# A change to a kernel

A Trainium2 kernel in raw Bass. Each change is traced through the code before it is run; then its result is given, and at the end why.

## The inputs

From the reference program:

~~~python
kernel_name = 'mk_prb_d1_jaxref_r8_866db7'
~~~

The reference program's inputs, by name, type and shape:

~~~text
L0_attn_x: float32 [8, 512, 128]
L0_attn_w_qkv: float32 [128, 3072]
L0_attn_w_out: float32 [1024, 128]
L0_attn_b_out: float32 [128]
L0_attn_logit_scale: float32 [16, 1, 1]
L0_ffn_Wqkv: float32 [6, 128, 3072]
L0_ffn_q_scale: float32 [6, 64]
L0_ffn_k_scale: float32 [6, 64]
L0_ffn_Wo: float32 [6, 1024, 128]
L0_ffn_ln_g: float32 [6, 128]
L0_ffn_ln_b: float32 [6, 128]
L0_ffn_W1: float32 [6, 128, 682]
L0_ffn_b1: float32 [6, 682]
L0_ffn_W2: float32 [6, 341, 128]
L0_ffn_b2: float32 [6, 128]
~~~

## The kernel

This version passes the check below. Parts that the changes do not touch are left out, as marked.

~~~python
from contextlib import ExitStack
import numpy as np
import concourse.bass as bass
from concourse import mybir
P = 128
ALU = mybir.AluOpType
ACT = mybir.ActivationFunctionType
F32 = mybir.dt.float32
I32 = mybir.dt.int32
BF16 = mybir.dt.bfloat16
X = mybir.AxisListType.X
DIM = 128
H, DH = 16, 64
PAIRS = H // 2
INNER = H * DH
WIN = 32
KEYS = 2 * WIN
CST = 3 * 128 + KEYS
SEQ = 512
NU = SEQ // P
NW = P // WIN
QK_SCALE = 8.0
MAX_LOG_SCALE = float(np.log(1.0 / 0.01))
NORM_FLOOR = 1e-24
EPS = 1e-5
FH = int(DIM * 4 * 2 / 3)
CH = [P, P, FH - 2 * P]
NC = len(CH)
ONES_ROW = 96
NEG = -1e30
ROOT_CONSTS = (3.0, 12.0, 768.0)
ROOT_SCALE = 8192.0
RS = 11
RS_POOL = 12
STEPS = PAIRS * NU
NB_ = 8
FOLD = {(0, 3): 0, (1, 0): 1, (1, 2): 2, (1, 3): 3}
class Turn:
    def __init__(self, l, b, c, v, first=False, last=False):
        self.l, self.b, self.c, self.v, self.first, self.last = l, b, c, v, first, last
        self.static = isinstance(b, int)
        self.t = l * (NB_ * NU) + b * NU + c
        self.f1, self.f2 = l * NB_ + b - 1, l * NB_ + b - 2
        self.ahead = v if not self.static or b < NB_ - 1 else 1 - v
    def has(self, k):
        if not self.static:
            return True
        n = self.b * NU + self.c + k
        return (not self.first or n >= 0) and (not self.last or n < NB_ * NU)
    def ffn(self, d):
        if not self.static:
            return True
        return (not self.first or self.b >= d) and (not self.last or self.b - d < NB_)
    def first_batch(self):
        return self.static and self.b == 0
    def finishes(self):
        return self.last and not (self.static and self.b < 2)
    def turn_of(self, b, c):
        return self.static and self.b == b and self.c == c
    def batch(self, d):
        return (self.b + d) % NB_ if self.static else self.b + d
def build(nc, x_in, consts, a_logit, a_bout, a_wqk, a_wv, a_wo, l_wqk, l_wv, l_wo, l_scale, l_w1, l_w2, l_small, out, xd, accd, vd):
    NB = x_in.shape[0]
    L = l_w1.shape[0]
    NBLK = NB * NU
    assert NB == NB_ and L % 2 == 0
    x_dram = x_in.rearrange("b (k p) d -> p (b k) d", p=P)
    out_dram = out.rearrange("b (k p) d -> b p k d", p=P)
    with ExitStack() as ctx:
        def sb(name, shape, dt=F32):
            return ctx.enter_context(nc.sbuf_tensor(name, shape, dt))
        credits = {}
        def sem(name, credit=0):
            s = ctx.enter_context(nc.semaphore(name))
            credits[name] = (s, credit)
            return s
        def at(name, n):
            return n + credits[name][1]
        x = sb("x", [P, NBLK * DIM])
        acc = sb("acc", [P, NBLK * DIM])
# ... lines 81 to 87 left out
        sq = sb("sq", [P, 2 * INNER])
# ... lines 89 to 96 left out
        wm = sb("wm", [P, 4 * INNER])
        wv = sb("wv", [P, PAIRS, DIM])
        wo = sb("wo", [P, PAIRS, DIM])
        cst = sb("cst", [P, CST])
        tab = sb("tab", [P, 2, NU, 2, DH])
# ... lines 102 to 110 left out
        rt = sb("rt", [P, 2 * H])
# ... lines 112 to 114 left out
        sc = sb("sc", [P, H])
        boutb = sb("boutb", [P, DIM])
        st = sb("st", [P, NU, 6])
        agg = sb("agg", [P, NU, 2])
        mv = sb("mv", [P, NBLK, 2])
        av = sb("av", [P, NBLK])
        rstd = sb("rstd", [P, NBLK])
        artmp = sb("artmp", [P, NBLK])
        ass = sb("ass", [P, NU * 4])
        arn = sb("arn", [P, NU * 4])
        art = sb("art", [P, NU * 4])
# ... lines 126 to 128 left out
        fhalf = sb("fhalf", [P, NU])
        frn = sb("frn", [P, NU])
        frt = sb("frt", [P, NU])
        xsh = sb("xsh", [P, NU, DIM])
# ... lines 133 to 137 left out
        fh = sb("fh", [P, NC, SEQ])
# ... lines 139 to 141 left out
        wqkL = (wm[:, 0:2 * INNER], acc[:, 0:2 * INNER])
        mhL = tuple(a[:, 2 * INNER:4 * INNER].rearrange("p (h d) -> p h d", h=H) for a in (wm, acc))
        wqkA = wqkL[0].rearrange("p (a c) -> p a c", a=PAIRS)
        eA = t12[:].rearrange("p (j s k) -> p j s k", j=NU, s=2)
        pTA = kpad[:].rearrange("p h c -> p (h c)")[:, 0:4 * NU * SEQ].rearrange("p (v s k q) -> p v s k q", v=2, s=2, k=SEQ // WIN)
        qkA = qn[:].rearrange("p (v u c) -> p v u c", v=2, u=NU)
        qTA, kTA = (qk[:].rearrange("p (i v c) -> p i v c", i=2, v=2)[:, i] for i in range(2))
# ... lines 149 to 151 left out
        ones = pT[:].rearrange("p n h q -> p (n h q)")[:, SEQ:2 * SEQ]
        rdenA = pT[:].rearrange("p n h q -> p (n h q)")[:, 0:SEQ]
        rB = pn[:, SEQ:2 * SEQ]
        vrep = (y[:], wm[:, 2 * INNER:4 * INNER].rearrange("p (k d) -> p k d", k=SEQ // WIN))
        oTA = es[:].rearrange("p (v c) -> p v c", v=2)
        xnn = pn[:, 0:SEQ]
        fnt = xnT[:]
        fg = qk[:, 0:SEQ]
        fxn = qk[:, 3 * SEQ:4 * SEQ]
        ps = ctx.enter_context(nc.psum_tensor("ps", [P, 8 * 512], F32))
        def bank(n, w=1):
            return ps[:, 512 * n:512 * (n + w)]
        pool0, pool1, pool2, pool3 = bank(0, 2), bank(2, 2), bank(4, 2), bank(6, 2)
        ps_x = bank(1)
        ps_q, ps_k, ps_v, ps_w = bank(4), bank(5), bank(6), bank(7)
        ps_heads = bank(4, 4).rearrange("p (g c) -> p g c", g=NW)
        ps_o = ps[:, 0:DIM]
        s_ld = sem("s_ld")
        s_wa = sem("s_wa")
        s_wq = sem("s_wq")
        s_wvo = sem("s_wvo")
        s_w1 = sem("s_w1")
        s_w2 = sem("s_w2")
        s_xd = sem("s_xd")
        s_accd = sem("s_accd")
        s_accr = sem("s_accr")
        s_wqs = sem("s_wqs")
        s_avg = sem("s_avg")
        s_mask = sem("s_mask")
        s_row = sem("s_row")
        s_zero = sem("s_zero")
        s_sc = sem("s_sc")
        s_m = sem("s_m")
        s_msb = sem("s_msb")
        s_tab = sem("s_tab")
        s_rs = sem("s_rs")
        l_fl = sem("l_fl")
        l_gs = sem("l_gs")
        l_rs = sem("l_rs")
        a_st = sem("a_st")
        a_mv = sem("a_mv")
        a_mvc = sem("a_mvc", 1)
        a_xn = sem("a_xn")
        a_xcp = sem("a_xcp", 1)
        a_xt = sem("a_xt")
# ... lines 197 to 206 left out
        a_dev = sem("a_dev")
# ... lines 208 to 217 left out
        a_e = sem("a_e")
# ... lines 219 to 223 left out
        a_y = sem("a_y")
# ... lines 225 to 262 left out
        f_zero = sem("f_zero")
# ... lines 264 to 280 left out
        def keys(odd, u):
            rows = slice(odd * DH, (odd + 1) * DH)
            return (kpad[rows].rearrange("p (a s) c -> p a s c", s=2)[:, :, odd, WIN + u * P:WIN + (u + 1) * P],
                    pool2[rows].rearrange("p (h c) -> p h c", h=PAIRS))
        def layers(eng, turn):
            def layer(l, v, first=False, last=False):
                for b in range(-1 if first else 0, 2):
                    for c in range(NU):
                        turn(Turn(l, b, c, v, first, last))
                with eng.Fori(2, NB - 1) as b:
                    for c in range(NU):
                        turn(Turn(l, b, c, v, first, last))
                for b in range(NB - 1, NB + 2 if last else NB):
                    for c in range(NU):
                        turn(Turn(l, b, c, v, first, last))
            layer(0, 0, first=True)
            with eng.Fori(0, L // 2 - 1) as pair:
                layer(pair * 2 + 1, 1)
                layer(pair * 2 + 2, 0)
            layer(L - 1, 1, last=True)
        def periods(b, first, last):
            for a in range(-2 if first else 0, PAIRS + 2 if last else PAIRS):
                yield a, b * PAIRS + a, lambda d, a=a: (not first or a + d >= 0) and (not last or a + d < PAIRS)
        def all_batches(eng, attend):
            attend(0, True, False)
            with eng.Fori(1, NB - 1) as b:
                attend(b, False, False)
            attend(NB - 1, False, True)
        def past(eng, s, n):
            if not (isinstance(n, int) and n <= 0):
                eng.wait_ge(s, n)
        def fold_part(s):
            if s.static and s.b == -1:
                return 0, 0, s.c
            if s.static and not s.last and (s.b, s.c) in FOLD:
                return s.l + 1, 1 - s.v, FOLD[s.b, s.c]
            return None
        def slot(h):
            return h % 2 * PAIRS + h // 2
        def heads(ap, n):
            return ap.rearrange("p (h d) -> p h d", h=n)
        def newton(pool, done, count, root, half, tmp, steps=range(RS_POOL), scaled=False):
            for step in steps:
                const = root_const[:, step // 4] if scaled else c15[:, 0:root.shape[-1]]
                to, a, b, op = ((tmp, root, root, ALU.mult), (tmp, tmp, half, ALU.mult),
                                (tmp, const, tmp, ALU.subtract), (root, root, tmp, ALU.mult))[step % 4]
                if step:
                    pool.wait_ge(done, count * RS_POOL + step)
                nc.gpsimd.tensor_tensor(to, a, b, op).then_inc(done, 1)
        def rsqrt(src, dst, tmp, calls, pre, const):
            steps = [0]
            def link(ins):
                steps[0] += 1
                ins.then_inc(s_rs, 1)
                if steps[0] < RS:
                    nc.vector.wait_ge(s_rs, calls * RS + steps[0])
            link(nc.vector.tensor_scalar(src[1], src[0], const, None, pre))
            v = src[1]
            link(nc.vector.tensor_scalar(dst.bitcast(I32), v.bitcast(I32), -0.5, float(0x5F3759DF), ALU.mult, ALU.add))
            for _ in range(3):
                link(nc.vector.scalar_tensor_tensor(out=tmp, in0=dst, scalar=-0.5, in1=dst, op0=ALU.mult, op1=ALU.mult))
                link(nc.vector.tensor_tensor(tmp, tmp, v, ALU.mult))
                link(nc.vector.scalar_tensor_tensor(out=dst, in0=tmp, scalar=1.5, in1=dst, op0=ALU.add, op1=ALU.mult))
        block = ctx.enter_context(nc.Block())
        @block.sync
        def _(sp):
            for s, credit in credits.values():
                if credit:
                    sp.sem_inc(s, credit)
            sp.dma_start(cst[:], consts[:, 0:CST]).then_inc(s_ld, 16)
            sp.dma_start(sc[:], a_logit.partition_broadcast(P)).then_inc(s_ld, 16)
            sp.dma_start(boutb[:], a_bout.partition_broadcast(P)).then_inc(s_ld, 16)
            sp.dma_start(tab[:].rearrange("p a b c d -> p (a b c d)"), consts[:, CST:]).then_inc(s_ld, 16)
            for b in range(NB):
                sp.dma_start(acc[:, b * SEQ:(b + 1) * SEQ].rearrange("p (k d) -> p k d", k=NU),
                             x_dram[:, b * NU:(b + 1) * NU, :]).then_inc(s_ld, 16)
            def layer_row(ap, l):
                return ap[bass.ds(l, 1)].rearrange("a p n -> (a p) n")
            def layer_projection(l, v):
                sp.dma_start(wqkL[v], layer_row(l_wqk, l)).then_inc(s_wq, 16)
            def layer_value_output(l):
                sp.dma_start(wv[:].rearrange("p h d -> p (h d)"), layer_row(l_wv, l)).then_inc(s_wvo, 16)
                sp.dma_start(wo[:].rearrange("p h d -> p (h d)"), layer_row(l_wo, l)).then_inc(s_wvo, 16)
            def layer_scales(l):
                sp.dma_start(qks[:].rearrange("p a d -> p (a d)"),
                             l_scale[bass.ds(l, 1)].rearrange("a n -> (a n)").partition_broadcast(P)).then_inc(s_wqs, 16)
            def layer_up(l):
                sp.dma_start(w1[:], layer_row(l_w1, l)).then_inc(s_w1, 16)
                sp.dma_start(sm[:], layer_row(l_small, l)).then_inc(s_w1, 16)
            def layer_down(l):
                sp.dma_start(w2[:].rearrange("p c d -> p (c d)"), layer_row(l_w2, l)).then_inc(s_w2, 16)
            def store_tokens(b):
                rows = x[:, bass.ds(b * SEQ, SEQ)].rearrange("p (k d) -> p k d", k=NU)
                to = xd[bass.ds(b, 1)].rearrange("a n d -> (a n) d")
                sp.dma_start(to[WIN:WIN + SEQ, 0:DH].rearrange("(k p) d -> p k d", p=P), rows[:, :, 0:DH]).then_inc(s_xd, 16)
                sp.dma_start(to[WIN + 1:WIN + SEQ + 1, DH:DIM].rearrange("(k p) d -> p k d", p=P),
                             rows[:, :, DH:DIM]).then_inc(s_xd, 16)
            sp.dma_start(wqkL[0], a_wqk).then_inc(s_wa, 16)
            sp.dma_start(wv[:].rearrange("p h d -> p (h d)"), a_wv).then_inc(s_wa, 16)
            sp.dma_start(wo[:].rearrange("p h d -> p (h d)"), a_wo).then_inc(s_wa, 16)
            layer_up(0)
            layer_down(0)
            layer_scales(0)
# ... lines 384 to 387 left out
            def store_sums(b):
                to, rows = accd[:, bass.ds(b * SEQ, SEQ)], acc[:, bass.ds(b * SEQ, SEQ)]
                sp.wait_ge(a_acc, (b + 1) * PAIRS)
                sp.dma_start(to, rows).then_inc(s_accd, 16)
# ... lines 392 to 414 left out
            sp.wait_ge(s_xd, 64 * NB)
            sp.wait_ge(f_zero, 1)
            def turn(s):
                c, t = s.c, s.t
                if s.turn_of(-1, 2):
                    store_sums(NB - 1)
                    layer_value_output(0)
                    sp.wait_ge(s_accd, 16 * NB)
                if s.has(4):
                    past(sp, l_y, t + 1)
                    rows = xd[bass.ds(s.batch(1), 1)].rearrange("a n d -> (a n) d")
                    sp.dma_start(xs[:, c], rows[WIN + c * P:WIN + (c + 1) * P]).then_inc(l_xs[c], 16)
                if c == 2 and s.ffn(2) and not s.finishes():
                    sp.wait_ge(s_xd, 32 * (2 * NB + s.f2 + 1))
                if s.has(3):
                    u = (c + 3) % NU
                    rows = xd[bass.ds(s.batch(c > 0), 1)].rearrange("a n d -> (a n) d")
                    sp.dma_start(xw[:, u], rows[u * P:(u + 1) * P]).then_inc(l_xw[u], 16)
                if s.turn_of(0, 0) and not s.last:
                    sp.wait_ge(s_m, (s.l + 1) * NU)
                    layer_value_output(s.l + 1)
                if s.turn_of(0, 3) and not s.last:
                    past(sp, l_pk, s.l * NBLK)
                    layer_projection(s.l + 1, 1 - s.v)
                    sp.wait_ge(s_tab, s.l + 1)
                    layer_scales(s.l + 1)
                if s.turn_of(1, 2) and not s.first:
                    sp.wait_ge(f_o, s.l * NB)
                    layer_down(s.l)
                if s.turn_of(1, 2) and s.last:
                    sp.wait_ge(l_o, s.l * NBLK)
                    sp.dma_start(wm[:], accd[:]).then_inc(s_accr, 16)
                if s.turn_of(NB - 1, 0) and not s.last:
# ... lines 448 to 468 left out
        def _(pool):
# ... lines 470 to 476 left out
            def copy_batch(b):
                pool.wait_ge(a_xn, b + 1)
                nc.gpsimd.tensor_copy(x[:, bass.ds(b * SEQ, SEQ)], xnn).then_inc(a_xcp, 1)
            def attend(b, first, last):
                for a, i, has in periods(b, first, last):
# ... lines 482 to 488 left out
                    if has(2):
# ... lines 490 to 497 left out
                        root = arn[:].rearrange("p (u c) -> p u c", u=NU)[:, :, 0:2]
                        pool.wait_ge(a_rs, (n + 1) * RS_POOL)
                        nc.gpsimd.tensor_tensor(root, root, sc[:, 2 * c:2 * c + 2].unsqueeze(1).to_broadcast([P, NU, 2]),
                                                ALU.mult).then_inc(a_sr, 1)
                        pool.wait_ge(a_sr, n + 1)
                        nc.gpsimd.tensor_tensor(heads(groups, NU * 4), heads(groups, NU * 4),
                                                arn[:].unsqueeze(2).to_broadcast([P, NU * 4, DH]), ALU.mult).then_inc(a_kn, 1)
                    if a == 5 and not last:
                        copy_batch(b + 1)
            copy_batch(0)
            all_batches(pool, attend)
            pool.wait_ge(a_acc, NB * PAIRS)
            nc.gpsimd.memset(kpad[:], 0.0).then_inc(s_zero, 1)
            def turn(s):
# ... lines 512 to 525 left out
                if c == 0 and s.ffn(1):
# ... lines 527 to 532 left out
                    pool.wait_ge(f_dv, n + 1)
                    pool.wait_ge(f_rs, (n + 1) * RS_POOL)
                    nc.gpsimd.tensor_tensor(heads(fnt, NU), heads(fnt, NU), frn[:].unsqueeze(2).to_broadcast([P, NU, DIM]),
                                            ALU.mult).then_inc(f_xn, 1)
            layers(pool, turn)
        @block.scalar
        def _(act):
            act.wait_ge(s_ld, 16 * (4 + NB))
            act.activation(mask[:], cst[:, P:P + KEYS].unsqueeze(1).to_broadcast([P, H // 2, KEYS]),
                           ACT.Copy).then_inc(s_mask, 1)
            act.activation(msel[:].rearrange("p a q -> p (a q)"), cst[:, P + KEYS:CST], ACT.Copy).then_inc(s_mask, 1)
            act.wait_ge(s_sc, 1)
            act.activation(sc[:], sc[:], ACT.Exp).then_inc(s_sc, 1)
            act.wait_ge(s_sc, 2)
            act.activation(sc[:], sc[:], ACT.Copy, scale=-1.0).then_inc(s_sc, 1)
            def copy_tokens(b):
                act.wait_ge(a_xt, b + 1)
                act.activation(xnT[:], ps_w, ACT.Copy).then_inc(a_xtsb, 1)
            def exponentials(a, n, j):
                t = n * NU + j
                act.wait_ge(a_mx, t + 1)
                past(act, a_T, t - 3)
                for h in range(2):
                    e = act.activation(eA[:, j, h], bank(j % 2 * 2 + h), ACT.Exp, bias=amx[:, j, h:h + 1], scale=-1.0,
                                       accum_out=aden[:, a % 2, j, h:h + 1])
                e.then_inc(a_e, 1)
            def attend(b, first, last):
                for a, i, has in periods(b, first, last):
# ... lines 561 to 578 left out
                    if has(1):
                        act.wait_ge(a_tq, i + 2)
                        act.activation(qTA[:, (a + 1) % 2], ps_q, ACT.Copy).then_inc(a_qT, 1)
                        act.wait_ge(a_tk, i + 2)
                        act.activation(kTA[:, (a + 1) % 2], ps_k, ACT.Copy).then_inc(a_kT, 1)
                    if has(-1):
                        n = i - 1
                        act.wait_ge(a_rb, n + 1)
                        past(act, a_ysb, n)
                        act.activation(rB, ps_v, ACT.Copy).then_inc(a_rB, 1)
                    if has(0):
                        exponentials(a, i, 1)
# ... lines 591 to 593 left out
            def copy_y(half, src):
                return act.activation(y[:].rearrange("p h (w q) -> p w h q", w=NW)[:, 2 * half:2 * half + 2],
                                      src.rearrange("p (w h q) -> p w h q", w=2, h=H), ACT.Copy)
            def gelu(n, c, layer):
                if c == 0:
                    act.wait_ge(f_bs, layer)
                act.wait_ge(f_u, n * NC + (c + 1))
                past(act, f_h, n * NC + c)
                act.activation(fg[0:CH[c], :], bank(7)[0:CH[c], :], ACT.Gelu,
                               bias=b1s[0:CH[c], NC + c:NC + c + 1]).then_inc(f_g, 1)
# ... lines 604 to 647 left out
            layers(act, turn)
        @block.vector
        def _(dve):
            dve.wait_ge(s_ld, 16 * (4 + NB))
            nc.vector.tensor_scalar(sc[:], sc[:], MAX_LOG_SCALE, None, ALU.min).then_inc(s_sc, 1)
            nc.vector.memset(xsh[0:1, 0, DH:DIM], 0.0).then_inc(f_zero, 1)
            nc.vector.memset(fh[DH:P, NC - 1], 0.0).then_inc(s_row, 1)
            dve.wait_ge(s_row, 1)
            nc.vector.memset(fh[ONES_ROW:ONES_ROW + 1, NC - 1], 1.0).then_inc(s_row, 1)
            dve.wait_ge(s_sc, 3)
            with dve.Fori(0, NB) as b:
                for u in range(NU):
                    if u == 0:
                        dve.wait_ge(a_mvc, at("a_mvc", b))
                    stat = nc.vector.bn_stats(st[:, u], acc[:, bass.ds(b * SEQ + u * P, P)])
                stat.then_inc(a_st, 1)
                dve.wait_ge(a_st, b + 1)
                nc.vector.memset(rt[:, 0:NU], 0.0)
                for u in range(NU):
                    stat = nc.vector.bn_aggr(agg[:, u], st[:, u])
                stat.then_inc(a_mv, 1)
                dve.wait_ge(a_mv, at("a_mv", b + 1))
                nc.vector.tensor_copy(mv[:, bass.ds(b * NU, NU)], agg[:]).then_inc(a_mvc, 1)
            dve.wait_ge(a_mvc, at("a_mvc", NB))
            rsqrt((mv[:, :, 1], av[:]), rstd[:], artmp[:], 0, ALU.add, EPS)
            dve.wait_ge(s_rs, RS)
            def normalize_tokens(b):
                tokens = acc[:, bass.ds(b * SEQ, SEQ)]
                dve.wait_ge(a_xcp, at("a_xcp", b))
                past(dve, a_xt, b)
                nc.vector.tensor_tensor(heads(xnn, NU), heads(tokens, NU),
                                        mv[:, bass.ds(b * NU, NU), 0:1].to_broadcast([P, NU, DIM]), ALU.subtract).then_inc(a_dev, 1)
                dve.wait_ge(a_dev, b + 1)
                nc.vector.tensor_tensor(heads(xnn, NU), heads(xnn, NU),
                                        rstd[:, bass.ds(b * NU, NU)].unsqueeze(2).to_broadcast([P, NU, DIM]),
                                        ALU.mult).then_inc(a_xn, 1)
                nc.vector.tensor_tensor(heads(tokens, NU), heads(tokens, NU), boutb[:].unsqueeze(1).to_broadcast([P, NU, DIM]),
                                        ALU.add).then_inc(a_b, 1)
            def smallest(n, j):
                dve.wait_ge(a_s, n * NU + j + 1)
                nc.vector.tensor_reduce(amx[:, j], bank(j % 2 * 2, 2).rearrange("p (s k) -> p s k", s=2), X,
                                        ALU.min).then_inc(a_mx, 1)
            def transpose_weights(a, n, j):
                dve.wait_ge(a_e, n * NU + j + 1)
                if j == 0:
                    past(dve, a_y, n - 1)
                nc.vector.transpose(pTA[:, a % 2, :, :, j * WIN:(j + 1) * WIN],
                                    eA[:, j].rearrange("p s (k c) -> p s k c", c=WIN)).then_inc(a_T, 1)
            def attend(b, first, last):
                for a, i, has in periods(b, first, last):
# ... lines 698 to 722 left out
                    if has(2):
# ... lines 724 to 730 left out
                        nc.vector.tensor_scalar(arn[:].bitcast(I32), ass[:].bitcast(I32), -0.5,
                                                float(0x5F3759DF - (1 << 22)), ALU.mult, ALU.add).then_inc(a_gs, 1)
                    if has(0):
                        smallest(i, 2)
                        transpose_weights(a, i, 1)
                    if a == 4 and not last:
                        normalize_tokens(b + 1)
                    if has(0):
                        smallest(i, 3)
                        transpose_weights(a, i, 2)
            normalize_tokens(0)
            all_batches(dve, attend)
            def scale_tables(l):
                dve.wait_ge(s_wqs, (l + 1) * 16)
                nc.vector.tensor_tensor(tabl[:, 0].rearrange("p b c d -> p b (c d)"), tab[:, 0].rearrange("p b c d -> p b (c d)"),
                                        qks[:].rearrange("p c d -> p (c d)").unsqueeze(1).to_broadcast([P, NU, 2 * DH]),
                                        ALU.mult)
                for lo, hi in ((0, DH // 2), (DH // 2, 0)):
                    t = nc.vector.tensor_tensor(tabl[:, 1, :, :, lo:lo + DH // 2], tab[:, 1, :, :, lo:lo + DH // 2],
                                                qks[:, :, hi:hi + DH // 2].unsqueeze(1).to_broadcast([P, NU, 2, DH // 2]),
                                                ALU.mult)
                t.then_inc(s_tab, 1)
                dve.wait_ge(s_tab, l + 1)
            def rotate(i, u, src, done):
                half = slice(i * INNER, (i + 1) * INNER)
                q3, t13, t23 = heads(src, H), heads(t1[:, half], H), heads(t2[:, half], H)
                nc.vector.tensor_tensor(t13, q3, tabl[:, 0, u, i].unsqueeze(1).to_broadcast([P, H, DH]), ALU.mult)
                for lo, hi in ((0, DH // 2), (DH // 2, 0)):
                    sine = nc.vector.tensor_tensor(
                        t23[:, :, lo:lo + DH // 2], q3[:, :, hi:hi + DH // 2],
                        tabl[:, 1, u, i, lo:lo + DH // 2].unsqueeze(1).to_broadcast([P, H, DH // 2]), ALU.mult)
                sine.then_inc(done, 1)
            def statistics(n):
                dve.wait_ge(f_ld, (n + 1) * 48)
                for k in range(NU):
                    stat = nc.vector.bn_stats(st[:, k], xsh[:, k])
                stat.then_inc(f_st, 1)
                dve.wait_ge(f_st, n + 1)
                nc.vector.memset(artmp[:, 0:NU], 0.0)
                for k in range(NU):
                    stat = nc.vector.bn_aggr(agg[:, k], st[:, k])
                stat.then_inc(f_mv, 1)
                dve.wait_ge(f_mv, n + 1)
                nc.vector.tensor_scalar(fhalf[:], agg[:, :, 1], EPS, 0.5, ALU.add, ALU.mult).then_inc(f_hv, 1)
                dve.wait_ge(f_hv, n + 1)
                nc.vector.tensor_scalar(frn[:].bitcast(I32), fhalf[:].bitcast(I32), -0.5, float(0x5F3759DF - (1 << 22)),
                                        ALU.mult, ALU.add).then_inc(f_gs, 1)
            def gate(n, c):
                dve.wait_ge(f_g, n * NC + (c + 1))
                if c == 0:
                    past(dve, f_o, n)
                nc.vector.scalar_tensor_tensor(out=fh[0:CH[c], c], in0=bank(6)[0:CH[c], :], scalar=b1s[0:CH[c], c:c + 1],
                                               in1=fg[0:CH[c], :], op0=ALU.add, op1=ALU.mult).then_inc(f_h, 1)
            def ffn_bias(l):
                dve.wait_ge(s_w1, (l + 1) * 32)
                past(dve, f_u, l * NB * NC)
                nc.vector.tensor_scalar(w1s[:], w1[:], sm[:, 0:1], None, ALU.mult).then_inc(f_w, 1)
                dve.wait_ge(f_b, l + 1)
                for half in range(2):
                    c0 = half * NC
                    nc.vector.tensor_tensor(b1s[:, c0:c0 + NC - 1], sm[:, 2 + c0:1 + c0 + NC], ps_x[:, c0:c0 + NC - 1], ALU.add)
                    last = nc.vector.tensor_tensor(b1s[0:CH[-1], c0 + NC - 1:c0 + NC], sm[0:CH[-1], 1 + c0 + NC:2 + c0 + NC],
                                                   ps_x[0:CH[-1], c0 + NC - 1:c0 + NC], ALU.add)
                last.then_inc(f_bs, 1)
                dve.wait_ge(f_bs, l + 1)
            def turn(s):
# ... lines 797 to 850 left out
                if s.has(3):
                    dve.wait_ge(l_rs, (t + 4) * RS_POOL)
                    dve.wait_ge(l_rotq, t + 4)
                    dve.wait_ge(l_rotk, t + 4)
                    past(dve, l_tk, t + 3)
                    nc.vector.tensor_tensor(heads(qn[:], 2 * H), heads(t1, 2 * H),
                                            rn[:].unsqueeze(2).to_broadcast([P, 2 * H, DH]), ALU.mult).then_inc(l_qn, 1)
            scale_tables(0)
            dve.wait_ge(s_avg, 3 + len(ROOT_CONSTS))
            layers(dve, turn)
        @block.tensor
        def _(pe):
            def fold(n, q):
                pe.wait_ge(s_wvo, (n + 1) * 32)
                for h in range(H):
                    to = slot(h)
                    if to // 4 == q:
                        rows = slice(h % 2 * DH, (h % 2 + 1) * DH)
                        m = nc.tensor.matmul(ps_x[:, to % 4 * DIM:(to % 4 + 1) * DIM], wv[rows, h // 2], wo[rows, h // 2],
                                             start=True, stop=True)
                m.then_inc(s_m, 1)
            def project(src, i, v, pool):
                for s in range(2):
                    m = nc.tensor.matmul(pool[:, s * 512:(s + 1) * 512], src,
                                         wqkL[v][:, i * INNER + s * 512:i * INNER + (s + 1) * 512], start=True, stop=True)
                return m
            def transposes(i, pool, src):
                for a in range(PAIRS):
                    t = nc.tensor.transpose(pool[:, a * P:(a + 1) * P], src[:, i * INNER + a * P:i * INNER + (a + 1) * P], ident)
                return t
            pe.wait_ge(s_ld, 16 * (4 + NB))
            pe.wait_ge(s_avg, 1)
            pe.wait_ge(s_mask, 2)
            pe.wait_ge(s_row, 2)
            pe.wait_ge(s_wa, 48)
            def transpose_tokens(b):
                pe.wait_ge(a_xn, b + 1)
                for u in range(NU):
                    t = nc.tensor.transpose(ps_w[:, u * P:(u + 1) * P], xnn[:, u * P:(u + 1) * P], ident)
                t.then_inc(a_xt, 1)
            def scores(a, i, j):
                t = i * NU + j
                if j == 0:
                    pe.wait_ge(a_qT, i + 1)
                    pe.wait_ge(a_kT, i + 1)
                past(pe, a_e, t - 1)
                for h in range(2):
                    rows = slice(h * DH, (h + 1) * DH)
                    m = nc.tensor.matmul(bank(j % 2 * 2 + h), qTA[rows, a % 2, j * P:(j + 1) * P], kTA[rows, a % 2],
                                         start=True, stop=True)
                m.then_inc(a_s, 1)
            def values_times(v, part):
                for k in range(part * 8, part * 8 + 8):
                    for h in range(2):
                        cols = slice(h * DH, (h + 1) * DH)
                        for g in range(NW):
                            rows = slice(g * WIN, (g + 1) * WIN)
                            m = nc.tensor.matmul(ps_heads[cols, g, 0:P], vrep[v][rows, k, cols], pTA[rows, v, h, k],
                                                 start=(k == 0), stop=(k == SEQ // WIN - 1), skip_group_check=True)
                return m
            def has(n0, d):
                return n0 is None or 0 <= n0 + d < NB * PAIRS
# ... lines 913 to 937 left out
            def attend_pair(m2, e, c, n0=None):
                i = m2 * 2 + e
                if has(n0, 1):
                    n = i + 1
                    pe.wait_ge(a_kn, n + 1)
                    for part, src, done in ((0, ps_q, a_tq), (1, ps_k, a_tk)):
# ... lines 944 to 947 left out
                        for u in range(NU):
                            m = nc.tensor.transpose(src[:, u * P:(u + 1) * P], qkA[:, 1 - e, u, part * P:(part + 1) * P], ident)
                        m.then_inc(done, 1)
                if has(n0, -1):
                    pe.wait_ge(a_rx, i)
                    if has(n0, 2):
                        pe.wait_ge(a_vsb, i + 3)
# ... lines 955 to 1002 left out
            def windows_times(u, pools):
                for new in range(2):
                    for w in range(NW):
                        rows = slice(w * WIN, (w + 1) * WIN)
                        m = nc.tensor.matmul(pools[w // 2][:, w % 2 * 512:(w % 2 + 1) * 512], (xs if new else xw)[rows, u],
                                             pT[rows, new].rearrange("p h q -> p (h q)"), start=(new == 0), stop=(new == 1),
                                             skip_group_check=True)
                return m
            def ffn_transpose(n):
                pe.wait_ge(f_xn, n + 1)
                past(pe, f_h, n * NC)
                for k in range(NU):
                    t = nc.tensor.transpose(bank(6)[:, k * P:(k + 1) * P], fnt[:, k * P:(k + 1) * P], ident)
                t.then_inc(f_xt, 1)
            def ffn_up(n, c):
                pe.wait_ge(f_T, n + 1)
                past(pe, f_x, n)
                past(pe, f_h, n * NC + c)
                for half in range(2):
                    m = nc.tensor.matmul(bank(6 + half)[0:CH[c], :],
                                         w1s[:, half * FH + c * P:half * FH + c * P + CH[c]], fxn, start=True, stop=True)
                m.then_inc(f_u, 1)
            def ffn_down(n):
                pe.wait_ge(f_h, (n + 1) * NC)
                for k in range(NU):
                    for c in range(NC):
                        rows = P if c < NC - 1 else ONES_ROW + 1
                        m = nc.tensor.matmul(bank(7)[:, k * DIM:(k + 1) * DIM], fh[0:rows, c, k * P:(k + 1) * P],
                                             w2[0:rows, c], start=(c == 0), stop=(c == NC - 1))
                m.then_inc(f_o, 1)
            def ffn_bias(l):
                pe.wait_ge(s_w1, (l + 1) * 32)
                for half in range(2):
                    for c in range(NC):
                        col = half * NC + c
                        m = nc.tensor.matmul(ps_x[0:CH[c], col:col + 1],
                                             w1[:, half * FH + c * P:half * FH + c * P + CH[c]], sm[:, 1:2], start=True, stop=True)
                m.then_inc(f_b, 1)
# ... lines 1041 to 1148 left out
                        past(pe, l_rk, t + 4)
                        past(pe, l_sqk, t + 4)
                    project(xT[:, c % 2], 1, s.ahead, pool1).then_inc(l_pk, 1)
            layers(pe, turn)
def constants():
    row = np.arange(P) % KEYS
    r = (row % WIN)[:, None]
    key = np.arange(KEYS)[None, :]
    first = (row >= WIN)[:, None]
    inside = (r <= key) & (key <= r + WIN) & (~first | (key >= WIN))
    mask = np.where(inside, 0.0, NEG)
    q = np.arange(P)[None, :]
    mine = q % WIN == r
    selects = [np.where(first, mine & (q < WIN), mine & (q >= WIN)), mine & ~first]
    half = np.arange(0, DH, 2, dtype=np.float32)
    inv_freq = (np.float32(1.0) / np.float32(10000.0) ** (half / np.float32(DH))).astype(np.float32)
    t = np.arange(SEQ, dtype=np.float32)
    freqs = t[:, None] * inv_freq[None, :]
    freqs = np.concatenate([freqs, freqs], -1)
    base = (half + np.float32(0.4 * DH)) / np.float32(1.4 * DH)
    scale = base[None, :] ** ((t - SEQ // 2) / np.float32(WIN // 2))[:, None]
    scale = np.concatenate([scale, scale], -1)
    sign = np.where(np.arange(DH) < DH // 2, -1.0, 1.0)
    cos, sin = np.cos(freqs), np.sin(freqs) * sign
    tables = np.stack([np.stack([cos * scale, cos / scale], 1), np.stack([sin * scale, sin / scale], 1)]) / ROOT_SCALE
    tables = tables.reshape(2, NU, P, 2, DH).transpose(2, 0, 1, 3, 4).reshape(P, -1)
    return np.ascontiguousarray(np.concatenate([np.eye(P), mask] + selects + [tables], 1).astype(np.float32))
def pairs_of_heads(w):
    lead = w.shape[:-2]
    n = w.shape[-1]
    w = w.reshape(*lead, PAIRS, P, n)
    return np.ascontiguousarray(np.moveaxis(w, -3, -2)).reshape(*lead, P, PAIRS * n)
def kernel(**inputs):
# ... lines 1182 to 1186 left out
    L = wqkv.shape[0]
# ... lines 1188 to 1216 left out
    aps = {k: nc.dram_tensor(f"in_{k}", v.shape, F32, kind="ExternalInput").ap() for k, v in arrays.items()}
    out = nc.dram_tensor("out_0_dram", x_in.shape, F32, kind="ExternalOutput").ap()
    xd = nc.dram_tensor("tokens_dram", [x_in.shape[0], WIN + SEQ + WIN, DIM], F32, kind="Internal").ap()
    accd = nc.dram_tensor("sums_dram", [P, x_in.shape[0] * SEQ], F32, kind="Internal").ap()
    vd = nc.dram_tensor("values_dram", [PAIRS, SEQ, DIM], F32, kind="Internal").ap()
# ... lines 1222 to 1225 left out
~~~

## The check

Each version is built for the chip and then run in the instruction-level simulator with its race detector on. The run must end, and the outputs must be finite and agree with the reference within bounds. A version can fail by a data race, a semaphore race, a deadlock, NaN or inf, wrong values, a read of memory that it has not written, or a refusal by the build. The simulator fills memory that was never written with NaN and refuses most reads of bytes that still belong to an earlier tile.

## Change 1, to the kernel above

~~~diff
--- before.py
+++ after.py
@@ -116,10 +116,7 @@
         boutb = sb("boutb", [P, DIM])
         st = sb("st", [P, NU, 6])
         agg = sb("agg", [P, NU, 2])
-        mv = sb("mv", [P, NBLK, 2])
-        av = sb("av", [P, NBLK])
-        rstd = sb("rstd", [P, NBLK])
-        artmp = sb("artmp", [P, NBLK])
+        gap = sb("gap", [P, NU])
         ass = sb("ass", [P, NU * 4])
         arn = sb("arn", [P, NU * 4])
         art = sb("art", [P, NU * 4])
@@ -142,6 +139,7 @@
         wqkL = (wm[:, 0:2 * INNER], acc[:, 0:2 * INNER])
         mhL = tuple(a[:, 2 * INNER:4 * INNER].rearrange("p (h d) -> p h d", h=H) for a in (wm, acc))
         wqkA = wqkL[0].rearrange("p (a c) -> p a c", a=PAIRS)
+        wv0, wo0 = sq[:, INNER:2 * INNER], fh[:, 0:2].rearrange("p c n -> p (c n)")
         eA = t12[:].rearrange("p (j s k) -> p j s k", j=NU, s=2)
         pTA = kpad[:].rearrange("p h c -> p (h c)")[:, 0:4 * NU * SEQ].rearrange("p (v s k q) -> p v s k q", v=2, s=2, k=SEQ // WIN)
         qkA = qn[:].rearrange("p (v u c) -> p v u c", v=2, u=NU)
@@ -167,6 +165,10 @@
         ps_heads = bank(4, 4).rearrange("p (g c) -> p g c", g=NW)
         ps_o = ps[:, 0:DIM]
         s_ld = sem("s_ld")
+        s_x0 = sem("s_x0")
+        s_x = sem("s_x")
+        s_wv0 = sem("s_wv0")
+        s_tb = sem("s_tb")
         s_wa = sem("s_wa")
         s_wq = sem("s_wq")
         s_wvo = sem("s_wvo")
@@ -184,13 +186,14 @@
         s_m = sem("s_m")
         s_msb = sem("s_msb")
         s_tab = sem("s_tab")
-        s_rs = sem("s_rs")
         l_fl = sem("l_fl")
         l_gs = sem("l_gs")
         l_rs = sem("l_rs")
         a_st = sem("a_st")
         a_mv = sem("a_mv")
-        a_mvc = sem("a_mvc", 1)
+        a_hv = sem("a_hv")
+        a_xg = sem("a_xg")
+        a_xr = sem("a_xr")
         a_xn = sem("a_xn")
         a_xcp = sem("a_xcp", 1)
         a_xt = sem("a_xt")
@@ -310,8 +313,6 @@
             if not (isinstance(n, int) and n <= 0):
                 eng.wait_ge(s, n)
         def fold_part(s):
-            if s.static and s.b == -1:
-                return 0, 0, s.c
             if s.static and not s.last and (s.b, s.c) in FOLD:
                 return s.l + 1, 1 - s.v, FOLD[s.b, s.c]
             return None
@@ -327,33 +328,25 @@
                 if step:
                     pool.wait_ge(done, count * RS_POOL + step)
                 nc.gpsimd.tensor_tensor(to, a, b, op).then_inc(done, 1)
-        def rsqrt(src, dst, tmp, calls, pre, const):
-            steps = [0]
-            def link(ins):
-                steps[0] += 1
-                ins.then_inc(s_rs, 1)
-                if steps[0] < RS:
-                    nc.vector.wait_ge(s_rs, calls * RS + steps[0])
-            link(nc.vector.tensor_scalar(src[1], src[0], const, None, pre))
-            v = src[1]
-            link(nc.vector.tensor_scalar(dst.bitcast(I32), v.bitcast(I32), -0.5, float(0x5F3759DF), ALU.mult, ALU.add))
-            for _ in range(3):
-                link(nc.vector.scalar_tensor_tensor(out=tmp, in0=dst, scalar=-0.5, in1=dst, op0=ALU.mult, op1=ALU.mult))
-                link(nc.vector.tensor_tensor(tmp, tmp, v, ALU.mult))
-                link(nc.vector.scalar_tensor_tensor(out=dst, in0=tmp, scalar=1.5, in1=dst, op0=ALU.add, op1=ALU.mult))
         block = ctx.enter_context(nc.Block())
         @block.sync
         def _(sp):
             for s, credit in credits.values():
                 if credit:
                     sp.sem_inc(s, credit)
+            def load_tokens(b, done):
+                sp.dma_start(acc[:, b * SEQ:(b + 1) * SEQ].rearrange("p (k d) -> p k d", k=NU),
+                             x_dram[:, b * NU:(b + 1) * NU, :]).then_inc(done, 16)
+            load_tokens(0, s_x0)
             sp.dma_start(cst[:], consts[:, 0:CST]).then_inc(s_ld, 16)
+            sp.dma_start(wqkL[0], a_wqk).then_inc(s_wa, 16)
+            sp.dma_start(wv[:].rearrange("p h d -> p (h d)"), a_wv).then_inc(s_wa, 16)
+            sp.dma_start(boutb[:], a_bout.partition_broadcast(P)).then_inc(s_ld, 16)
             sp.dma_start(sc[:], a_logit.partition_broadcast(P)).then_inc(s_ld, 16)
-            sp.dma_start(boutb[:], a_bout.partition_broadcast(P)).then_inc(s_ld, 16)
-            sp.dma_start(tab[:].rearrange("p a b c d -> p (a b c d)"), consts[:, CST:]).then_inc(s_ld, 16)
-            for b in range(NB):
-                sp.dma_start(acc[:, b * SEQ:(b + 1) * SEQ].rearrange("p (k d) -> p k d", k=NU),
-                             x_dram[:, b * NU:(b + 1) * NU, :]).then_inc(s_ld, 16)
+            sp.dma_start(wo[:].rearrange("p h d -> p (h d)"), a_wo).then_inc(s_wa, 16)
+            for b in range(1, NB):
+                load_tokens(b, s_x)
+            sp.dma_start(tab[:].rearrange("p a b c d -> p (a b c d)"), consts[:, CST:]).then_inc(s_tb, 16)
             def layer_row(ap, l):
                 return ap[bass.ds(l, 1)].rearrange("a p n -> (a p) n")
             def layer_projection(l, v):
@@ -375,9 +368,8 @@
                 sp.dma_start(to[WIN:WIN + SEQ, 0:DH].rearrange("(k p) d -> p k d", p=P), rows[:, :, 0:DH]).then_inc(s_xd, 16)
                 sp.dma_start(to[WIN + 1:WIN + SEQ + 1, DH:DIM].rearrange("(k p) d -> p k d", p=P),
                              rows[:, :, DH:DIM]).then_inc(s_xd, 16)
-            sp.dma_start(wqkL[0], a_wqk).then_inc(s_wa, 16)
-            sp.dma_start(wv[:].rearrange("p h d -> p (h d)"), a_wv).then_inc(s_wa, 16)
-            sp.dma_start(wo[:].rearrange("p h d -> p (h d)"), a_wo).then_inc(s_wa, 16)
+            sp.dma_start(wv0, l_wv[0]).then_inc(s_wv0, 16)
+            sp.dma_start(wo0, l_wo[0]).then_inc(s_wv0, 16)
             layer_up(0)
             layer_down(0)
             layer_scales(0)
@@ -418,8 +410,6 @@
                 c, t = s.c, s.t
                 if s.turn_of(-1, 2):
                     store_sums(NB - 1)
-                    layer_value_output(0)
-                    sp.wait_ge(s_accd, 16 * NB)
                 if s.has(4):
                     past(sp, l_y, t + 1)
                     rows = xd[bass.ds(s.batch(1), 1)].rearrange("a n d -> (a n) d")
@@ -435,6 +425,8 @@
                     layer_value_output(s.l + 1)
                 if s.turn_of(0, 3) and not s.last:
                     past(sp, l_pk, s.l * NBLK)
+                    if s.first:
+                        sp.wait_ge(s_accd, 16 * NB)
                     layer_projection(s.l + 1, 1 - s.v)
                     sp.wait_ge(s_tab, s.l + 1)
                     layer_scales(s.l + 1)
@@ -502,8 +494,13 @@
                         pool.wait_ge(a_sr, n + 1)
                         nc.gpsimd.tensor_tensor(heads(groups, NU * 4), heads(groups, NU * 4),
                                                 arn[:].unsqueeze(2).to_broadcast([P, NU * 4, DH]), ALU.mult).then_inc(a_kn, 1)
+                    if a == 2 and not last:
+                        pool.wait_ge(a_xg, b + 2)
+                        newton(pool, a_xr, b + 1, frn[:], fhalf[:], frt[:])
                     if a == 5 and not last:
                         copy_batch(b + 1)
+            pool.wait_ge(a_xg, 1)
+            newton(pool, a_xr, 0, frn[:], fhalf[:], frt[:])
             copy_batch(0)
             all_batches(pool, attend)
             pool.wait_ge(a_acc, NB * PAIRS)
@@ -537,7 +534,7 @@
             layers(pool, turn)
         @block.scalar
         def _(act):
-            act.wait_ge(s_ld, 16 * (4 + NB))
+            act.wait_ge(s_ld, 16 * 3)
             act.activation(mask[:], cst[:, P:P + KEYS].unsqueeze(1).to_broadcast([P, H // 2, KEYS]),
                            ACT.Copy).then_inc(s_mask, 1)
             act.activation(msel[:].rearrange("p a q -> p (a q)"), cst[:, P + KEYS:CST], ACT.Copy).then_inc(s_mask, 1)
@@ -581,6 +578,11 @@
                         act.activation(qTA[:, (a + 1) % 2], ps_q, ACT.Copy).then_inc(a_qT, 1)
                         act.wait_ge(a_tk, i + 2)
                         act.activation(kTA[:, (a + 1) % 2], ps_k, ACT.Copy).then_inc(a_kT, 1)
+                    if last and a == PAIRS:
+                        for q in range(NU):
+                            act.wait_ge(s_m, q + 1)
+                            act.activation(mhL[0][:, q * 4:(q + 1) * 4].rearrange("p h d -> p (h d)"), bank(q),
+                                           ACT.Copy).then_inc(s_msb, 1)
                     if has(-1):
                         n = i - 1
                         act.wait_ge(a_rb, n + 1)
@@ -648,38 +650,32 @@
             layers(act, turn)
         @block.vector
         def _(dve):
-            dve.wait_ge(s_ld, 16 * (4 + NB))
-            nc.vector.tensor_scalar(sc[:], sc[:], MAX_LOG_SCALE, None, ALU.min).then_inc(s_sc, 1)
-            nc.vector.memset(xsh[0:1, 0, DH:DIM], 0.0).then_inc(f_zero, 1)
-            nc.vector.memset(fh[DH:P, NC - 1], 0.0).then_inc(s_row, 1)
-            dve.wait_ge(s_row, 1)
-            nc.vector.memset(fh[ONES_ROW:ONES_ROW + 1, NC - 1], 1.0).then_inc(s_row, 1)
-            dve.wait_ge(s_sc, 3)
-            with dve.Fori(0, NB) as b:
+            def token_statistics(b):
+                if isinstance(b, int):
+                    dve.wait_ge(s_x0, 16)
                 for u in range(NU):
-                    if u == 0:
-                        dve.wait_ge(a_mvc, at("a_mvc", b))
                     stat = nc.vector.bn_stats(st[:, u], acc[:, bass.ds(b * SEQ + u * P, P)])
                 stat.then_inc(a_st, 1)
                 dve.wait_ge(a_st, b + 1)
-                nc.vector.memset(rt[:, 0:NU], 0.0)
+                nc.vector.memset(gap[:], 0.0)
                 for u in range(NU):
                     stat = nc.vector.bn_aggr(agg[:, u], st[:, u])
                 stat.then_inc(a_mv, 1)
-                dve.wait_ge(a_mv, at("a_mv", b + 1))
-                nc.vector.tensor_copy(mv[:, bass.ds(b * NU, NU)], agg[:]).then_inc(a_mvc, 1)
-            dve.wait_ge(a_mvc, at("a_mvc", NB))
-            rsqrt((mv[:, :, 1], av[:]), rstd[:], artmp[:], 0, ALU.add, EPS)
-            dve.wait_ge(s_rs, RS)
+            def token_guess(b):
+                dve.wait_ge(a_mv, b + 1)
+                nc.vector.tensor_scalar(fhalf[:], agg[:, :, 1], EPS, 0.5, ALU.add, ALU.mult).then_inc(a_hv, 1)
+                dve.wait_ge(a_hv, b + 1)
+                nc.vector.tensor_scalar(frn[:].bitcast(I32), fhalf[:].bitcast(I32), -0.5, float(0x5F3759DF - (1 << 22)),
+                                        ALU.mult, ALU.add).then_inc(a_xg, 1)
             def normalize_tokens(b):
                 tokens = acc[:, bass.ds(b * SEQ, SEQ)]
                 dve.wait_ge(a_xcp, at("a_xcp", b))
                 past(dve, a_xt, b)
-                nc.vector.tensor_tensor(heads(xnn, NU), heads(tokens, NU),
-                                        mv[:, bass.ds(b * NU, NU), 0:1].to_broadcast([P, NU, DIM]), ALU.subtract).then_inc(a_dev, 1)
+                nc.vector.tensor_tensor(heads(xnn, NU), heads(tokens, NU), agg[:, :, 0:1].to_broadcast([P, NU, DIM]),
+                                        ALU.subtract).then_inc(a_dev, 1)
                 dve.wait_ge(a_dev, b + 1)
-                nc.vector.tensor_tensor(heads(xnn, NU), heads(xnn, NU),
-                                        rstd[:, bass.ds(b * NU, NU)].unsqueeze(2).to_broadcast([P, NU, DIM]),
+                dve.wait_ge(a_xr, (b + 1) * RS_POOL)
+                nc.vector.tensor_tensor(heads(xnn, NU), heads(xnn, NU), frn[:].unsqueeze(2).to_broadcast([P, NU, DIM]),
                                         ALU.mult).then_inc(a_xn, 1)
                 nc.vector.tensor_tensor(heads(tokens, NU), heads(tokens, NU), boutb[:].unsqueeze(1).to_broadcast([P, NU, DIM]),
                                         ALU.add).then_inc(a_b, 1)
@@ -735,10 +731,24 @@
                         transpose_weights(a, i, 1)
                     if a == 4 and not last:
                         normalize_tokens(b + 1)
+                    if a == 2 and not last:
+                        token_statistics(b + 1)
                     if has(0):
                         smallest(i, 3)
                         transpose_weights(a, i, 2)
+                    if a == 2 and not last:
+                        token_guess(b + 1)
+            token_statistics(0)
+            token_guess(0)
+            dve.wait_ge(s_ld, 16 * 3)
             normalize_tokens(0)
+            nc.vector.tensor_scalar(sc[:], sc[:], MAX_LOG_SCALE, None, ALU.min).then_inc(s_sc, 1)
+            nc.vector.memset(xsh[0:1, 0, DH:DIM], 0.0).then_inc(f_zero, 1)
+            nc.vector.memset(fh[DH:P, NC - 1], 0.0).then_inc(s_row, 1)
+            dve.wait_ge(s_row, 1)
+            nc.vector.memset(fh[ONES_ROW:ONES_ROW + 1, NC - 1], 1.0).then_inc(s_row, 1)
+            dve.wait_ge(s_sc, 3)
+            dve.wait_ge(s_x, 16 * (NB - 1))
             all_batches(dve, attend)
             def scale_tables(l):
                 dve.wait_ge(s_wqs, (l + 1) * 16)
@@ -766,7 +776,7 @@
                     stat = nc.vector.bn_stats(st[:, k], xsh[:, k])
                 stat.then_inc(f_st, 1)
                 dve.wait_ge(f_st, n + 1)
-                nc.vector.memset(artmp[:, 0:NU], 0.0)
+                nc.vector.memset(gap[:], 0.0)
                 for k in range(NU):
                     stat = nc.vector.bn_aggr(agg[:, k], st[:, k])
                 stat.then_inc(f_mv, 1)
@@ -855,20 +865,27 @@
                     past(dve, l_tk, t + 3)
                     nc.vector.tensor_tensor(heads(qn[:], 2 * H), heads(t1, 2 * H),
                                             rn[:].unsqueeze(2).to_broadcast([P, 2 * H, DH]), ALU.mult).then_inc(l_qn, 1)
+            dve.wait_ge(s_tb, 16)
             scale_tables(0)
             dve.wait_ge(s_avg, 3 + len(ROOT_CONSTS))
             layers(dve, turn)
         @block.tensor
         def _(pe):
-            def fold(n, q):
-                pe.wait_ge(s_wvo, (n + 1) * 32)
+            def products(q, a, b, to_bank):
                 for h in range(H):
                     to = slot(h)
                     if to // 4 == q:
                         rows = slice(h % 2 * DH, (h % 2 + 1) * DH)
-                        m = nc.tensor.matmul(ps_x[:, to % 4 * DIM:(to % 4 + 1) * DIM], wv[rows, h // 2], wo[rows, h // 2],
+                        m = nc.tensor.matmul(to_bank[:, to % 4 * DIM:(to % 4 + 1) * DIM], a[rows, h // 2], b[rows, h // 2],
                                              start=True, stop=True)
                 m.then_inc(s_m, 1)
+            def fold(n, q):
+                pe.wait_ge(s_wvo, n * 32)
+                products(q, wv, wo, ps_x)
+            def fold_first(q):
+                pe.wait_ge(s_wv0, 32)
+                pe.wait_ge(a_e, NB * STEPS - (q < 2))
+                products(q, wv0.rearrange("p (h d) -> p h d", h=PAIRS), wo0.rearrange("p (h d) -> p h d", h=PAIRS), bank(q))
             def project(src, i, v, pool):
                 for s in range(2):
                     m = nc.tensor.matmul(pool[:, s * 512:(s + 1) * 512], src,
@@ -878,10 +895,7 @@
                 for a in range(PAIRS):
                     t = nc.tensor.transpose(pool[:, a * P:(a + 1) * P], src[:, i * INNER + a * P:i * INNER + (a + 1) * P], ident)
                 return t
-            pe.wait_ge(s_ld, 16 * (4 + NB))
-            pe.wait_ge(s_avg, 1)
-            pe.wait_ge(s_mask, 2)
-            pe.wait_ge(s_row, 2)
+            pe.wait_ge(s_ld, 16 * 3)
             pe.wait_ge(s_wa, 48)
             def transpose_tokens(b):
                 pe.wait_ge(a_xn, b + 1)
@@ -948,6 +962,9 @@
                         for u in range(NU):
                             m = nc.tensor.transpose(src[:, u * P:(u + 1) * P], qkA[:, 1 - e, u, part * P:(part + 1) * P], ident)
                         m.then_inc(done, 1)
+                if n0 == NB * PAIRS:
+                    for q in range(NU):
+                        fold_first(q)
                 if has(n0, -1):
                     pe.wait_ge(a_rx, i)
                     if has(n0, 2):
@@ -1149,6 +1166,10 @@
                         past(pe, l_rk, t + 4)
                         past(pe, l_sqk, t + 4)
                     project(xT[:, c % 2], 1, s.ahead, pool1).then_inc(l_pk, 1)
+            pe.wait_ge(s_avg, 1)
+            pe.wait_ge(s_mask, 2)
+            pe.wait_ge(s_row, 2)
+            pe.wait_ge(s_msb, NU)
             layers(pe, turn)
 def constants():
     row = np.arange(P) % KEYS
~~~

### Trace

1. The diff, hunk by hunk.
- `mv`, `av`, `rstd` and `artmp` go and `gap` [P,4] comes.
- `wv0` is named on `sq[:, 1024:2048]`, `wo0` on `fh[:, 0:2]`.
- Semaphores `s_x0`, `s_x`, `s_wv0`, `s_tb`, `a_hv`, `a_xg`, `a_xr` come; `s_rs` and `a_mvc` go.
- `fold_part` loses its b = -1 case, and `rsqrt` goes.
- SP reorders the loads. `s_ld` now gets 3 increments of 16, and layer 0's wv/wo go to `wv0`/`wo0`.
- SP moves the `s_accd` wait to turn (0,3).
- Pool runs `newton` on `frn`, `fhalf`, `frt` per batch.
- ACT copies banks 0-3 into `mhL[0]` at `last and a == PAIRS`.
- DVE computes statistics per batch, using `agg`, `st`, `gap`.
- PE gains `fold_first(q)` into `bank(q)` at `n0 == NB * PAIRS`; its startup waits on `s_avg`, `s_mask` and `s_row` move before `layers`.

2. Do the loads and counts agree? `cst`, `boutb` and `sc` give `s_ld` = 48, matching the printed `16 * 3` waits on ACT, DVE and PE. Batch 0 gives `s_x0` = 16. Batches 1..7 give `s_x` = 112 = `16 * (NB - 1)`. `tab` gives `s_tb` = 16, awaited before `scale_tables(0)`. `s_wa` still reaches 48. Pool's opening lines are left out, so whether they wait on `s_ld` is not shown. The printed counts close.

3. Is the per-batch rsqrt ordered? For b = 0, bn_stats gives `a_st` 1 and the aggregate gives `a_mv` 1. `fhalf` is written, `a_hv` is 1, then `frn` is written and `a_xg` is 1. Pool waits `a_xg` 1 and runs 12 steps to `a_xr` = 12. DVE waits `a_xr` 12 before reading `frn`. At a = 2 of batch 0 the pool waits `a_xg` 2 = b+2 and starts its count at 12; DVE at a = 4 waits 24. At the last refill, b = 6, the waits are `a_xg` 8 and `a_xr` 96. No refill runs for b = 7. The last multiply stands before the next guess on the DVE queue, and the next pool pass waits for that guess. Initialisation of `c15` is left out; its printed use is otherwise unchanged. No failure appears here.

4. Can `agg` be overwritten early? At a = 2, `token_statistics(b+1)` writes it after `normalize_tokens(b)` subtracted and DVE waited `a_dev` b+1. `gap` has one engine and no reader. That closes on `dve.wait_ge(a_dev, b + 1)`.

5. Do the later waits on sums and weights still count? `fold(n, q)` waits `s_wvo` n*32. The load for layer 1 is the first on that semaphore, giving 32 for n = 1. `layer_projection(1, 1)` writes the low half of `acc`, and SP now waits `s_accd` 128 before it. The fold copies for later layers are in left-out lines. The printed thresholds agree.

6. Are the source tiles of `fold_first` legal? `wv0` and `wo0` are each 1024 columns, viewed as [P,8,128]; the row slices start at 0 or 64 for both operands. `fh[:, 0:2]` excludes chunk 2, which DVE memsets. The first FFN gate on `fh` depends on later PE products. Attention's use of `sq` is in left-out lines and is not settled.

7. Are banks 0-3 free? Scores use bank `j % 2 * 2 + h`. `a_e` totals 8*32 = 256. Banks 0 and 1 last serve j = 2, whose exponentials make 255; the wait is `NB * STEPS - 1` = 255. Banks 2 and 3 last serve j = 3, and the wait is 256. Each DVE minimum precedes its exponential. The score accesses close.

8. Is the destination of the copies free? `mhL[0]` is `wm[:, 2 * INNER:4 * INNER]`. The line `vrep = (y[:], wm[:, 2 * INNER:4 * INNER]...)` gives the same bytes to `vrep[1]`, the value operand of odd pairs in `values_times`. The last pair is 63, and its `pTA` half is a % 2 = 1, so its product reads `vrep[1]`.

9. When does pair 63 use it? `values_times` takes `pTA[rows, v, h, k]` whole, including the 32 columns of j = 3. DVE's printed period 63 ends at `smallest(i, 3)` and `transpose_weights(a, i, 2)`. The j = 3 transpose therefore belongs to period 64 or later. PE in period 64 runs the four `fold_first` calls before `if has(n0, -1)`, the block for pair 63, where it waits `a_rx` 64. The reciprocal broadcast fills `ps_v`, bank 6, and `ps_heads` uses banks 4-7 including bank 6. This indicates that the broadcast and its copy to `rB` precede the pair's value products. Parts of `attend_pair` are left out, so their exact position is inferred.

10. What holds ACT back? Its new block waits only `s_m` q+1 and then writes `mhL[0]`. `s_m` comes from `fold_first`, whose waits are `s_wv0` and `a_e`. Neither says that `vrep[1]` has been loaded for pair 63 or that its value products are done. ACT's own `a_rb` wait for pair 63 comes after the new copies.

11. Which kind of failure does that give? If the product is gated by the `rB` copy, PE reads folded layer weights in place of values. But the replicated values of pair 63 also reach `vrep[1]` by another writer, and the consumer that needs their arrival is the later product. The printed ACT waits give no edge from that write to the copy. If the product is not gated by `rB`, PE's reads themselves overlap ACT's writes. The Trainium skill's overview page says engines are independent processors and that unsynchronised access to the same memory is a real hazard. An earlier, unseen PE wait on the load could turn this into purely wrong values.

12. Ranking. The riskiest access is ACT's write of `mhL[0]` at a == PAIRS over `vrep[1]`, still owed to pair 63. No printed line closes it. The forecast is a data race first, with wrong values as the alternative if hidden waits order everything, and a pass only if the hidden PE schedule finishes pair 63 before the fold.

Verdict before the run: it fails with a data race (chance of passing: 22 in 100).

### Result

The version failed with a data race.

~~~text
RaceCondition: Single-core race (core 0)
WRITE(wm) without proper synchronization with prior op WRITE(wm) that updates a_vr1 to 2000, but this WRITE only waited on a_vr1 >= 1984. The prior op is SDMA packets on HWDGE queue of SP (qSPDynamicHW) engines 0,1,2,3,4,5,6,7,8,9,10,11,12,13,14,15 (#376 on engine 0).
Prior Instruction I-635 :  SP DMACopy wait:S[a_y]>=62 out=[dt.float32@wm_set+2048:[[4096, 32], [128, 16], [1, 128]]] in=[dt.float32@values_dram_set+458752:[[128, 32], [4096, 16], [1, 128]]] queue=qSPDynamicHW mode=Copy oob_is_err=True cce_op=AluOpType.bypass single_packet=False ant_dge_precooked=True  update:S[a_vr1]+=16
Current Instruction I-7580 : ACT Activation wait:S[s_m]>=1 out=[dt.float32@wm_set+2048:[[4096, 128], [1, 512]]] in=[dt.float32@ps_set:[[4096, 128], [1, 512]], 0, 1, 0] func=ActivationFunctionType.Copy  update:S[s_msb]++1
~~~

## Trying a fix

Steps 8 to 10 hold: I-7580 has only `a_vr1` 1984 behind it, while pair 63's load I-635 raises it to 2000. ACT needs `a_y` 64, after `rB`. Likewise `s_wvo` 32 no longer implies `s_accd` 128 for copies into `mhL[1]`; that wait belongs before `layer_value_output(1)`.

~~~diff
--- before.py
+++ after.py
@@ -422,10 +422,10 @@
                     sp.dma_start(xw[:, u], rows[u * P:(u + 1) * P]).then_inc(l_xw[u], 16)
                 if s.turn_of(0, 0) and not s.last:
+                    if s.first:
+                        sp.wait_ge(s_accd, 16 * NB)
                     sp.wait_ge(s_m, (s.l + 1) * NU)
                     layer_value_output(s.l + 1)
                 if s.turn_of(0, 3) and not s.last:
                     past(sp, l_pk, s.l * NBLK)
-                    if s.first:
-                        sp.wait_ge(s_accd, 16 * NB)
                     layer_projection(s.l + 1, 1 - s.v)
                     sp.wait_ge(s_tab, s.l + 1)
@@ -579,5 +579,6 @@
                         act.wait_ge(a_tk, i + 2)
                         act.activation(kTA[:, (a + 1) % 2], ps_k, ACT.Copy).then_inc(a_kT, 1)
-                    if last and a == PAIRS:
+                    if last and a == PAIRS + 1:
+                        act.wait_ge(a_y, NB * PAIRS)
                         for q in range(NU):
                             act.wait_ge(s_m, q + 1)
~~~

Pair 63's product likely raises `a_y` to 64 after its loads and its `rB`, so waiting for 64 in period 65 orders the copy behind both without a cycle. SP's earlier `s_accd` wait puts the sums' stores before the layer 1 fold. The remaining risk is an unseen PE write to banks 0 to 3 in the last two periods, or an unseen use of `sq` or `fh`; a pass is likelier than not. Chance of passing: 77 in 100.

The patched version passed the check.

The run confirms the second hunk: the copy waits for `a_y` 64 and the race is gone, though what raises `a_y` was a guess at left-out lines. No run tested the moved `s_accd` wait alone, and it adds unneeded order: each engine of SP's queue reads the stored sums before its later `s_wvo` writes. SP now holds that wait earlier. The patched version was not run on a chip.

## Why change 1 failed

An engine's write over bytes that a DMA fills must be ordered after that DMA's completion and the last read, directly or through a chain; the code and the check's message bear this out. Before the change the fold came at b = -1, in `layers`, after attention.

A chip would likely be harmed (not run): PE queues the folds before the `has(n0, -1)` block, so ACT may replace values that the product has yet to read.

The trace in hindsight. Steps 8 to 11 decided it, and step 11 named the reported pair of accesses. Recounted: 256 and 255 for `a_e`, 96 for `a_xr`, 48 for `s_ld`. Step 9's place for the value products, and the remarks on `sq`, `c15` and later fold copies, rested on left-out lines. The result settles that no hidden wait gave ACT the load's completion; the patched version's run shows no fault from `sq` or `c15`. The product's read of `vrep[1]` against the copy is not in the message, and the `a_y` wait is meant to order that too.

To carry over. When work for the next phase is moved into the last period of the current one, list every alias of its destination and check which parity's buffer the final item still uses. The new writer must be ordered, directly or through a chain, after that item's loads and its last reads.
